# Selective scan, mixture-of-experts, attention and low-rank feed-forward layers over four batches

A Trainium2 kernel in Tile, and a series of changes to it. Each change is traced through the code, then its result is given.

`scan_layer` works through the batches and calls `between(b)`, which traces `tail_batch(b - 1)` for the previous batch, so that scan work and tail work can overlap. A tail batch runs `experts` and `combine` on the routing kept in `self.slots` and `self.place`, then `prologue`, `attention` and `last_layers`; `route` transposes a batch of `x1`, ranks its experts in `places` and scatters its tokens into `rows[b]`. The last batch runs in a second, larger room `wide`, and `second_layer_exact` runs only if a sum of exponentials exceeds `LIMIT`. SBUF tiles share slots by tag (in `NARROW`, five for "k4" and eight for "kw"), and PSUM banks share the tags "o" and "p" (in `NARROW_BANKS`, one bank and three). Tile derives the semaphores from the tiles' accesses, and `depend` adds explicit edges, such as each scatter into `rows` after the zero fill of `clear`.

## The inputs

The reference program's inputs, by name, type and shape:

~~~text
x: float32 [4, 384, 32, 32]
L0_conv_x_proj_weight: float32 [4, 44, 384]
L0_conv_dt_projs_weight: float32 [4, 384, 12]
L0_conv_dt_projs_bias: float32 [4, 384]
L0_conv_A_logs: float32 [1536, 16]
L0_conv_Ds: float32 [1536]
L0_conv_ln_weight: float32 [384]
L0_conv_ln_bias: float32 [384]
L0_ffn_gate_w: float32 [384, 4]
L0_ffn_gate_b: float32 [4]
L0_ffn_w1: float32 [4, 384, 1536]
L0_ffn_b1: float32 [4, 1536]
L0_ffn_w2: float32 [4, 1536, 384]
L0_ffn_b2: float32 [4, 384]
L1_conv_w_qkv: float32 [512, 384]
L1_conv_w_out: float32 [384, 512]
L1_conv_b_out: float32 [384]
L1_ffn_c_fc_1: float32 [1536, 32]
L1_ffn_c_fc_2: float32 [1, 12]
L1_ffn_c_proj_1: float32 [32, 1536]
L1_ffn_c_proj_2: float32 [12, 1]
~~~

## The kernel

This version passes the check below. Parts that the changes do not touch are left out, as marked.

~~~python
from contextlib import ExitStack, nullcontext
import numpy as np
import concourse.bass as bass
import concourse.tile as tile
from concourse import mybir
from concourse.masks import make_identity
F32 = mybir.dt.float32
I32 = mybir.dt.int32
AF = mybir.ActivationFunctionType
ALU = mybir.AluOpType
AX = mybir.AxisListType
PSUM = bass.MemoryType.PSUM
DRAM = bass.MemoryType.DRAM
P = 128
B = 4
D = 384
DC = D // P
HW = 32
L = HW * HW
HF = 512
NH = L // HF
KG = 4
ORDER = (0, 1, 3, 2)
NS = 16
R = 12
XD = R + 2 * NS
XA = P // 2
XP = XA + XD
NE = 4
TOP = 2
HID = 1536
FC = HID // P
SLOT = 256
NROW = (TOP * L // P + NE - 1) * P
NFULL = TOP * L // SLOT
NHALF = (NROW - NFULL * SLOT) // P
NSLOT = NFULL + NHALF
HEADS = 8
HD = 64
LIMIT = 1e30
INNER = HEADS * HD
MB = L // P
DB = 32
NB = D // DB
NJ = P // DB
NG = NS // NJ
KR = 32
KJ = D // KR
_COLS = [
# ... lines 50 to 58 left out
COL = {}
# ... lines 60 to 63 left out
NCOL = _at
NARROW = {"kw": 8, "k12": 2, "k4": 5, "got": 1, "bb": 2}
WIDE = {"kw": 10, "k12": 3, "k4": 4, "got": 2, "bb": 2}
EXACT = {"kw": 4, "k12": 2, "k4": 4, "got": 2}
FORWARD = 20000
NARROW_BANKS = {"o": 1, "p": 3}
WIDE_BANKS = {"o": 2, "p": 6}
class Room:
    def __init__(self, tc, ctx, name, bufs):
        self.tc, self.name, self.bufs = tc, name, bufs
        self.sb = ctx.enter_context(tc.tile_pool(name=name, bufs=1, reuse_waits="tile"))
    def open_banks(self, ctx, banks):
        self.banks = banks
        self.ps = ctx.enter_context(
            self.tc.tile_pool(name=self.name + "_ps", bufs=1, space=PSUM, reuse_waits="tile")
        )
    def tile(self, shape, tag, name):
        return self.sb.tile(shape, F32, tag=tag, name=name, bufs=self.bufs.get(tag, 1))
    def bank(self, tag, name):
        return self.ps.tile([P, HF], F32, tag=tag, name=name, bufs=self.banks[tag])
def halves(i):
    return slice(i * HF, (i + 1) * HF)
class Body:
    def __init__(self, ctx, tc, a):
        self.tc, self.nc, self.a = tc, tc.nc, a
        nc = self.nc
        const = ctx.enter_context(tc.tile_pool(name="const", bufs=1))
        self.const = const
        nc.scalar.preload_act_table_set("natural_log_exp_and_others")
        self.cols = const.tile([P, NCOL], F32, tag="cols", name="cols")
        nc.scalar.dma_start(out=self.cols, in_=a["cols"])
        self.ident = const.tile([P, P], F32, tag="ident", name="ident")
        make_identity(nc, self.ident)
        self.ones = const.tile([P, P], F32, tag="ones", name="ones")
        nc.gpsimd.memset(self.ones, 1.0)
        self.eps5 = const.tile([P, 1], F32, tag="eps5", name="eps5")
        nc.gpsimd.memset(self.eps5, 1e-5)
        self.eps6 = const.tile([P, 1], F32, tag="eps6", name="eps6")
        nc.gpsimd.memset(self.eps6, 1e-6)
        self.minus1 = const.tile([P, 1], F32, tag="minus1", name="minus1")
        nc.gpsimd.memset(self.minus1, -1.0)
        self.c2mean = const.tile([P, 1], F32, tag="c2mean", name="c2mean")
# ... lines 106 to 108 left out
    def exp_again(self, ins):
        with self.tc.issue_after(ins), self.tc.high_priority():
            self.nc.scalar.preload_act_table_set("natural_log_exp_and_others")
    def inverse_root(self, out, var, eps, scale=1.0):
        self.nc.scalar.activation(out, var, AF.Ln, bias=eps, scale=scale)
        self.nc.scalar.activation(out, out, AF.Exp, scale=-0.5)
    def col(self, name, i):
        at = COL[name][0] + i
        return self.cols[:, at : at + 1]
    def layernorm(self, src, dst, eps, psum, work, parts=range(NH)):
        nc = self.nc
        for i in parts:
            sl = halves(i)
            mean = psum.tile([P, HF], F32, tag="ps", name="ln_mean")
# ... lines 123 to 129 left out
            for c in range(DC):
                sq = work.tile([P, HF], F32, tag="k2", name="ln_sq", bufs=6)
                nc.scalar.activation(sq, dst[:, c, sl], AF.Square)
                sqs.append(sq)
            var = psum.tile([P, HF], F32, tag="ps", name="ln_var")
# ... lines 135 to 139 left out
    def scan_layer(self, x1, between):
        nc, tc, a = self.nc, self.tc, self.a
        with ExitStack() as ctx:
            wp = ctx.enter_context(tc.tile_pool(name="s_w", bufs=1))
            work = ctx.enter_context(tc.tile_pool(name="s_work", bufs=1))
            dram = ctx.enter_context(tc.tile_pool(name="s_dram", bufs=3, space=DRAM))
            dap = ctx.enter_context(tc.tile_pool(name="s_da", bufs=2, space=PSUM))
            psum = ctx.enter_context(tc.tile_pool(name="s_ps", bufs=2, space=PSUM))
            wx = wp.tile([P, DC, KG // 2, XP], F32, tag="wx", name="wx")
            nc.scalar.dma_start(out=wx, in_=a["wx"].rearrange("(c p) k m -> p c k m", p=P))
            nega = wp.tile([P, KG * NB * NG], F32, tag="nega", name="nega")
# ... lines 151 to 153 left out
            dsum = wp.tile([P, DC], F32, tag="dsum", name="dsum")
# ... lines 155 to 158 left out
            sel = wp.tile([P, DB], F32, tag="sel", name="sel")
# ... lines 160 to 162 left out
            def start(b):
                x = work.tile([P, DC, L], F32, tag="u", name="u")
                src = a["x"][b].rearrange("(c p) l -> p c l", p=P)
                if b > 0:
                    nc.sync.dma_start(out=x, in_=src)
                    self.layernorm(x, x, self.eps6, psum, work)
                    return x
                for i in range(NH):
                    nc.sync.dma_start(out=x[:, :, halves(i)], in_=src[:, :, halves(i)])
                self.layernorm(x, x, self.eps6, psum, work, parts=[0])
                return x
            def finish(b, y, i):
                self.layernorm(y, y, self.eps5, psum, work, parts=[i])
                for c in range(DC):
# ... lines 177 to 181 left out
                    x = work.tile([P, HF], F32, tag="k2", name="x", bufs=6)
# ... lines 183 to 201 left out
            for n, unit in enumerate(units):
# ... lines 203 to 211 left out
                if n % NH == 0:
                    carry = wp.tile([P, NB * NG], F32, tag=f"carry{n // NH % 2}", name="carry")
                if k == 0 and i == 0:
                    y = work.tile([P, DC, L], F32, tag="y", name="y")
                for c in range(DC):
                    acc = psum.tile([P, HF], F32, tag="ps", name="acc")
# ... lines 218 to 239 left out
    def project(self, unit, u, wx, work, dram, psum, made):
# ... lines 241 to 244 left out
        def rows_of(c):
            if by_cols:
                return u[:, c, :].rearrange("p (h w) -> p h w", h=HW)[:, :, w]
            return u[:, c, halves(i)]
        def to_rows(ap):
            return ap.rearrange("p (w h) -> p h w", h=HW) if by_cols else ap
        def part(c):
            if by_cols:
                return u[:, c, :].rearrange("p (h w) -> p w h", h=HW)[:, w, :]
            return u[:, c, halves(i)]
        def split(ap):
            return ap.rearrange("p (w h) -> p w h", h=HW) if by_cols else ap
        def k2(name, shape=(P, HF)):
            return work.tile([*shape], F32, tag="k2", name=name, bufs=6)
# ... lines 259 to 261 left out
        if k < KG // 2:
            ps = psum.tile([P, HF], F32, tag="ps", name="xd_ps")
# ... lines 264 to 269 left out
            both = dram.tile([XP, HF], F32, tag=f"both{k}{i}", name="both")
# ... lines 271 to 279 left out
        for g in range(NG):
            bc = work.tile([P, 2, HF], F32, tag="bcs", name="bcs", bufs=5)
# ... lines 282 to 286 left out
        dd = dram.tile([2, D, HF], F32, tag="dd", name="dd")
        made += [bcs, dd]
        yield
        def begin(c):
            ps = psum.tile([P, HF], F32, tag="ps", name="dt_ps")
# ... lines 292 to 310 left out
        def behind(engine):
            if self.place_behind is None:
                return nullcontext()
            return self.tc.issue_after(self.place_behind[engine])
# ... lines 315 to 332 left out
    def chunk(self, unit, first, c, fed, carry, nega, sel, acc, work, dap):
# ... lines 334 to 337 left out
        for q in range(NJ // 2):
            pair = []
            at = c * P + q * 2 * DB
            for s in range(2):
                t = work.tile([P, 2, HF], F32, tag="dtr", name="dtr", bufs=7)
# ... lines 343 to 349 left out
        def run(ap):
            return ap[:, ::-1] if k >= 2 else ap
        last = 0 if k >= 2 else HF - 1
        for g in range(NG):
            bc = bcs[g]
            out = []
            for q in range(NJ // 2):
                bx = work.tile([P, 2, HF], F32, tag="bx", name="bx", bufs=6)
# ... lines 358 to 362 left out
                for j in range(2):
                    block = c * NJ + 2 * q + j
                    col = (k * NB + block) * NG + g
                    da = dap.tile([P, HF], F32, tag="da", name="da")
# ... lines 367 to 369 left out
                    hold = carry[:, at + j : at + j + 1]
                    h = bx[:, j, :] if q == 0 else da
                    nc.vector.tensor_tensor_scan(
                        run(h), run(da), run(bx[:, j, :]), 0.0 if first else hold,
                        ALU.mult, ALU.add,
                    )
                    if q == 1:
                        if first:
                            nc.vector.tensor_copy(hold, h[:, last : last + 1])
                        dve = nc.vector.tensor_mul(bx[:, j, :], h, cg).ins
                if q == 0:
                    if first:
                        for j in range(2):
                            nc.vector.tensor_copy(
# ... lines 384 to 396 left out
            self.place_behind = {"pool": pool, "dve": dve}
            yield
    def open_tail(self, ctx):
        nc, tc, a = self.nc, self.tc, self.a
        self.dram = ctx.enter_context(tc.tile_pool(name="t_dram", bufs=1, space=DRAM))
        self.x2 = [
            self.dram.tile([L, D], F32, tag=f"x2_{b}", name=f"x2_{b}") for b in range(B)
        ]
        self.sums = self.const.tile(
            [P, B, HEADS // 2, MB * 2, NH], F32, tag="sums", name="sums"
        )
        return Room(tc, ctx, "t", NARROW)
    def tail_batch(self, b, x1, room):
        if b == 0:
            self.moe_consts(room)
            self.route(b, x1, room)
        xc = self.first_layer(b, room)
        self.second_layer(b, xc, room, lambda: b + 2 < B and self.route(b + 1, x1, room))
    def first_layer(self, b, room):
        self.experts(b, self.slots, room)
        with self.tc.high_priority(offset=FORWARD):
            xt, xn = self.combine(b, *self.place, room)
            return self.prologue(xt, xn, room)
    def second_layer(self, b, xc, room, between):
        att = self.attention(xc, self.sums[:, b], room)
        between()
        with self.tc.high_priority(offset=FORWARD):
            self.last_layers(b, att, room)
    def overflow(self, room):
        nc = self.nc
        flag = self.const.tile([1, 1], I32, tag="flag", name="flag")
        top = room.tile([P, 1], "top", "top")
        nc.vector.tensor_reduce(
            top, self.sums.rearrange("p b t m i -> p (b t m i)"), AX.X, ALU.max
        )
        ps = room.bank("p", "top_ps")
        nc.tensor.matmul(ps[:1, :P], top, self.ident, start=True, stop=True)
        nc.vector.tensor_reduce(top[:1, :], ps[:1, :P], AX.X, ALU.max)
        nc.vector.tensor_scalar(flag, top[:1, :], LIMIT, None, op0=ALU.is_gt)
        return flag
    def tokens(self, b):
        return self.x2[b].rearrange("(m p) d -> p m d", p=P)
    def stats(self, xt, eps, room):
        nc = self.nc
        st = room.tile([P, MB, 6], "st", "st")
        mv = room.tile([P, MB, 2], "mv", "mv")
        rstd = room.tile([P, MB], "rstd", "rstd")
        for m in range(MB):
            nc.vector.bn_stats(st[:, m, :], xt[:, m, :])
            nc.vector.bn_aggr(mv[:, m, :], st[:, m, :])
        self.inverse_root(rstd, mv[:, :, 1], eps)
        return mv[:, :, 0], rstd
    def less_mean(self, mean, rstd, room, tag):
        less = room.tile([P, MB], tag, "less")
        ps = room.bank("p", "less_ps")[:, :MB]
        self.nc.scalar.copy(ps, rstd)
        self.nc.vector.scalar_tensor_tensor(less, mean, -1.0, ps, op0=ALU.mult, op1=ALU.mult)
        return less
    def moe_consts(self, room):
        nc, a, wp = self.nc, self.a, self.const
        turn = wp.tile([P, DC, P + NE], F32, tag="turn", name="turn")
        wg = turn[:, :, P:]
        nc.sync.dma_start(out=wg, in_=a["wg"].rearrange("(c p) e -> p c e", p=P))
        for c in range(DC):
            nc.vector.tensor_copy(turn[:, c, :P], self.ident)
        ps = room.bank("p", "wg_ps")
        for c in range(DC):
            nc.tensor.matmul(ps[:, :NE], self.ones, wg[:, c, :], start=(c == 0), stop=(c == DC - 1))
        for c in range(DC):
            nc.vector.scalar_tensor_tensor(
                wg[:, c, :], ps[:, :NE], -1.0 / D, wg[:, c, :], op0=ALU.mult, op1=ALU.add
            )
        self.turn = turn
        bg = wp.tile([P, NE], F32, tag="bg", name="bg")
        nc.sync.dma_start(out=bg, in_=a["bg"].partition_broadcast(P))
        self.bg = bg
        def count(name, shape, pattern, base=0, channel=0):
            i = wp.tile([P, *shape], I32, tag=name, name=name + "_i")
            nc.gpsimd.iota(i, pattern=pattern, base=base, channel_multiplier=channel)
            f = i.bitcast(F32)
            nc.vector.tensor_copy(f, i)
            return f
        before = count("before", [P], [[1, P]], channel=-1)
        nc.vector.tensor_scalar(before, before, 0.0, None, op0=ALU.is_gt)
        self.before = before
        lower = count("lower", [NE, NE], [[1, NE], [-1, NE]])
        nc.vector.tensor_scalar(lower, lower, 0.0, None, op0=ALU.is_gt)
        self.lower = lower
        self.full = count("full", [L // P], [[P, L // P]])
        self.slot_at = count("slot_at", [NSLOT], [[1, NSLOT]])
        size = NROW
        self.zero = wp.tile([P, P], F32, tag="zero", name="zero")
        nc.gpsimd.memset(self.zero, 0.0)
        self.rows, self.made = [], []
        for b in range(B):
            self.rows.append(self.dram.tile([size, D], F32, tag=f"rows{b}", name=f"rows{b}"))
            self.made.append(self.dram.tile([size, D], F32, tag=f"made{b}", name=f"made{b}"))
    def clear(self, b):
        nc = self.nc
        self.zeroed = []
        for at in range(0, NROW, P):
            ins = nc.sync.dma_start(
                out=self.rows[b][at : at + P, :].rearrange("p (c d) -> p c d", c=DC),
                in_=self.zero.unsqueeze(1).to_broadcast([P, DC, P]),
            ).ins
            self.depend(ins, self.under_way[b])
            self.zeroed.append(ins)
    def depend(self, later, earlier):
        self.tc.add_manual_dep(
            later, earlier.name,
            mybir.DependencyInfo(mybir.DependencyClass.Sync, mybir.DependencyReason.DATA),
            reason="order",
        )
    def route(self, b, x1, room):
        self.clear(b)
        with self.tc.high_priority(offset=FORWARD):
            self.place, self.slots = self.spread(b, x1, room)
    def spread(self, b, x1, room):
        nc = self.nc
        src = x1[b].rearrange("(c p) l -> p c l", p=P)
        st = room.tile([P, MB, 6], "r_st", "st")
        mv = room.tile([P, MB, 2], "r_mv", "mv")
        rstd = room.tile([P, MB], "r_rstd", "rstd")
        sc = room.tile([P, MB, NE], "sc", "sc")
        def evict(ps, xt, sc):
            ps = ps[:, :, : DC * (P + NE)].rearrange("p o (c e) -> p o c e", c=DC)
            nc.scalar.copy(xt.rearrange("p o (c e) -> p o c e", c=DC), ps[:, :, :, :P])
            nc.vector.tensor_reduce(
                sc, ps[:, :, :, P:].rearrange("p o c e -> p o e c"), AX.X, ALU.add
            )
        for m in [*range(MB // 2, MB, 2), *range(0, MB // 2, 2)]:
            x = room.tile([P, DC, 2 * P], "k4", "x")
            nc.sync.dma_start(out=x, in_=src[:, :, m * P : (m + 2) * P])
            xt = room.tile([P, 2, D], "k4", "xt")
            for o in range(2):
                ps = room.bank("p", "tt_ps")
                cols = slice(o * P, (o + 1) * P)
                for c in range(DC):
                    nc.tensor.matmul(
                        ps[:, c * (P + NE) : (c + 1) * (P + NE)], x[:, c, cols], self.turn[:, c, :],
                        start=True, stop=True,
                    )
                evict(ps.unsqueeze(1), xt[:, o : o + 1, :], sc[:, m + o : m + o + 1, :])
            for o in range(2):
                nc.vector.bn_stats(st[:, m + o, :], xt[:, o, :])
                nc.vector.bn_aggr(mv[:, m + o, :], st[:, m + o, :])
            nc.sync.dma_start(out=self.tokens(b)[:, m : m + 2, :], in_=xt)
        self.inverse_root(rstd, mv[:, :, 1], self.eps5)
        nc.vector.tensor_mul(sc, sc, rstd.unsqueeze(2).to_broadcast([P, MB, NE]))
        nc.vector.tensor_add(sc, sc, self.bg.unsqueeze(1).to_broadcast([P, MB, NE]))
        less = self.less_mean(mv[:, :, 0], rstd, room, "r_less")
        pos, gate, expert = self.places(sc, room)
        placed = []
        for m in range(MB):
            if m % 2 == 0:
                xt = room.tile([P, 2, D], "k4", "xt")
                nc.sync.dma_start(out=xt, in_=self.tokens(b)[:, m : m + 2, :])
            nc.scalar.activation(
                xt[:, m % 2, :], xt[:, m % 2, :], AF.Identity,
                bias=less[:, m : m + 1], scale=rstd[:, m : m + 1],
            )
            for k in range(TOP):
                put = nc.gpsimd.indirect_dma_start(
                    out=self.rows[b][:, :],
                    out_offset=bass.IndirectOffsetOnAxis(ap=pos[:, k, m : m + 1], axis=0),
                    in_=xt[:, m % 2, :], in_offset=None,
                ).ins
                for other in placed:
                    self.tc.declare_no_dep(put, other, reason="rows of different tokens")
                for other in self.zeroed:
                    self.depend(put, other)
                placed.append(put)
        return (pos, gate), (expert, placed)
    def places(self, sc, room):
        nc = self.nc
        nt = MB
        area = room.bank("o", "places")
        used_up = [0]
        def small(shape):
            lo = used_up[0]
            used_up[0] = lo + int(np.prod(shape[1:]))
            letters = "abcd"[: len(shape) - 1]
            return area[:, lo : used_up[0]].rearrange(
                f"p ({' '.join(letters)}) -> p {' '.join(letters)}",
                **dict(zip(letters, shape[1:])),
            )
        def over(v):
            return v.unsqueeze(2).to_broadcast([P, nt, NE])
# ... lines 585 to 595 left out
        above = room.tile(shape, "g_above", "g_above")
# ... lines 597 to 601 left out
        rank = room.tile([P, nt, NE], "g_rank", "g_rank")
# ... lines 603 to 605 left out
        for k in range(TOP):
            nc.vector.tensor_scalar(chosen[:, k], number, float(k), None, op0=ALU.is_equal)
        nc.vector.tensor_scalar(rank, number, float(TOP), None, op0=ALU.is_lt)
        nc.vector.tensor_mul(prob, prob, rank)
        nc.vector.tensor_reduce(red, prob, AX.X, ALU.add)
        nc.vector.tensor_scalar_add(red, red, 1e-9)
        part = room.tile([P, nt], "g_red", "g_red")
        nc.vector.reciprocal(part, red)
        nc.vector.tensor_mul(sc, prob, over(part))
        ps = room.bank("p", "cnt_ps")
        n = nt * NE
        flat = rank.rearrange("p m e -> p (m e)")
# ... lines 618 to 621 left out
        run = room.tile([P, nt, NE], "g_run", "g_run")
# ... lines 623 to 628 left out
        need = room.tile([P, NE, ns], "g_need", "g_need")
# ... lines 630 to 634 left out
        blocks = room.tile([P, NE], "g_blocks", "g_blocks")
# ... lines 636 to 640 left out
        first = room.tile([P, 2, NE + 1], "g_first", "g_first")
# ... lines 642 to 645 left out
        more = room.tile([P, 1], "g_more", "g_more")
# ... lines 647 to 649 left out
        full, back = room.tile([P, NE], "g_full", "g_full"), small([P, NE])
# ... lines 651 to 665 left out
        ends = room.tile([P, nt, NE], "g_ends", "g_ends")
# ... lines 667 to 674 left out
        row = room.tile([P, nt, NE], "g_row", "g_row")
        nc.vector.tensor_add(row, at, ends)
        pick = room.tile([P, 2, TOP, nt, NE], "g_pick", "g_pick")
# ... lines 678 to 685 left out
        pos = room.sb.tile([P, TOP, nt], I32, tag="g_pos", name="g_pos", bufs=2)
        nc.vector.tensor_copy(pos, picked[:, 0])
        def later(n, before, name):
            flags = room.tile([P, n, NE - 1], "g_" + name, "g_" + name)
            nc.vector.tensor_tensor(
                flags, self.slot_at[:, :n].unsqueeze(2).to_broadcast([P, n, NE - 1]),
                before[:, 1:NE].unsqueeze(1).to_broadcast([P, n, NE - 1]), op=ALU.is_ge,
            )
            return flags
        ef = room.tile([P, NSLOT], "g_ef", "g_ef")
# ... lines 696 to 698 left out
        half = room.tile([P, 2, NHALF], "g_half", "g_half")
# ... lines 700 to 707 left out
        expert = room.sb.tile([P, NSLOT], I32, tag="g_expert", name="g_expert", bufs=2)
        nc.vector.tensor_copy(expert, ef)
        weight = room.tile([P, TOP, nt], "g_weight", "g_weight")
        nc.vector.tensor_copy(weight, picked[:, 1])
        return pos, weight, expert
    def experts(self, b, routed, room):
# ... lines 714 to 718 left out
        def fetch(s):
# ... lines 720 to 723 left out
            bb = room.tile([P, FC + D], "bb", "bb")
            nc.sync.dma_start(out=bb, in_=a["bb"][one].rearrange("e p x -> (e p) x"))
            w1, w2 = [], []
            for q in range(nw):
                w = room.tile([P, DC, wf * P], "kw", "w1")
# ... lines 729 to 734 left out
            for q in range(nw):
                w = room.tile([P, wf, D], "kw", "w2")
# ... lines 737 to 743 left out
        def extent(s):
            full = min(s, NFULL)
            return full * SLOT + (s - full) * P, SLOT if s < NFULL else P
        def gather(s):
            at, size = extent(s)
            xs = room.tile([P, size // P, D], "k4", "xs")
# ... lines 750 to 754 left out
            xc = room.tile([P, DC, size], "k4", "xc")
# ... lines 756 to 767 left out
        for s in range(NSLOT):
            w1, w2, bb = weights
            at, size = extent(s)
            hs = room.tile([P, FC, size], "k12", "hs")
# ... lines 772 to 787 left out
            y = room.tile([P, size // P, D], "k4", "y")
            for t in range(size // P):
                out = room.bank("o", "y_ps")
                for f in range(FC):
                    nc.tensor.matmul(
# ... lines 793 to 795 left out
                nc.vector.tensor_add(y[:, t, :], out[:, :D], bb[:, FC:])
            queue = nc.sync if s + 1 < NSLOT else nc.scalar
            queue.dma_start(
                out=made[at : at + size, :].rearrange("(t p) d -> p t d", p=P), in_=y
            )
    def combine(self, b, pos, gate, room):
        nc = self.nc
        xt = room.tile([P, MB, D], "k12", "xt")
        nc.sync.dma_start(out=xt, in_=self.tokens(b))
        diag = []
        for k in range(TOP):
            d = room.tile([P, MB, P], "k4", "diag")
            nc.gpsimd.tensor_mul(
                d, self.ident.unsqueeze(1).to_broadcast([P, MB, P]),
                gate[:, k, :].unsqueeze(2).to_broadcast([P, MB, P]),
            )
            diag.append(d)
        got = []
        for m in range(MB):
            got.append(room.tile([P, TOP, D], "kw", "got"))
            for k in range(TOP):
                nc.gpsimd.indirect_dma_start(
                    out=got[m][:, k, :], out_offset=None, in_=self.made[b][:, :],
                    in_offset=bass.IndirectOffsetOnAxis(ap=pos[:, k, m : m + 1], axis=0),
                )
        for m in range(MB):
            ps = room.bank("p", "w_ps")[:, :D]
            for k in range(TOP):
                nc.tensor.matmul(
                    ps, diag[k][:, m, :], got[m][:, k, :], start=(k == 0), stop=(k == TOP - 1)
                )
            nc.vector.tensor_add(xt[:, m, :], xt[:, m, :], ps)
        nc.sync.dma_start(out=self.tokens(b), in_=xt)
        return xt, [got[m][:, 0, :] for m in range(MB)]
    def prologue(self, xt, xn, room):
        nc = self.nc
        mean, rstd = self.stats(xt, self.eps6, room)
        less = self.less_mean(mean, rstd, room, "less")
        for m in range(MB):
            nc.scalar.activation(
                xn[m], xt[:, m, :], AF.Identity, bias=less[:, m : m + 1], scale=rstd[:, m : m + 1]
            )
        xc = room.tile([P, DC, L], "k12", "xc")
        for i in range(NH):
            for c in range(DC):
                ps = room.bank("p", "tc_ps")
                for j in range(HF // P):
                    nc.tensor.transpose(
                        ps[:, j * P : (j + 1) * P], xn[i * (HF // P) + j][:, c * P : (c + 1) * P],
                        self.ident,
                    )
                nc.scalar.copy(xc[:, c, halves(i)], ps)
        return xc
    def attention(self, xc, sums, room):
        nc, a = self.nc, self.a
        def project(t):
            wq = room.tile([P, DC, P], "got", "wqkv")
            nc.sync.dma_start(
                out=wq, in_=a["wqkv"][:, t * P : (t + 1) * P].rearrange("(c p) e -> p c e", p=P)
            )
            w = room.tile([P, L], "kw", "w")
            for i in range(NH):
                ps = room.bank("p", "w_ps")
                for c in range(DC):
                    nc.tensor.matmul(
                        ps, wq[:, c, :], xc[:, c, halves(i)], start=(c == 0), stop=(c == DC - 1)
                    )
                nc.scalar.copy(w[:, halves(i)], ps)
            vt = room.tile([P, MB, P], "kw", "vt")
            for i in range(NH):
                ps = room.bank("p", "v_ps")
                for j in range(HF // P):
                    m = i * (HF // P) + j
                    nc.tensor.transpose(
                        ps[:, j * P : (j + 1) * P], w[:, m * P : (m + 1) * P], self.ident
                    )
                nc.scalar.copy(
                    vt[:, i * (HF // P) : (i + 1) * (HF // P), :].rearrange("p m e -> p (m e)"), ps
                )
            return w, vt
        def scores(t, w, i, j, before):
            ex = room.tile([P, 2, HF], "k4", "ex")
            banks, done = [room.bank("p", "s_ps") for _ in range(2)], []
            for o, ps in enumerate(banks):
                rows = slice(o * HD, (o + 1) * HD)
                ins = nc.tensor.matmul(
                    ps, w[rows, j * P : (j + 1) * P], w[rows, halves(i)], start=True, stop=True
                ).ins
                if o == 0 and before is not None:
                    self.depend(ins, before)
            for o, ps in enumerate(banks):
                done.append(nc.scalar.activation(
                    ex[:, o, :], ps, AF.Exp, scale=HD**-0.5,
                    accum_out=sums[:, t, 2 * j + o, i : i + 1],
                ).ins)
            return ex, done
        def divide(t, att):
            inv = room.tile([P, 2 * MB], "inv", "inv")
            nc.vector.tensor_reduce(inv, sums[:, t], AX.X, ALU.add)
            nc.vector.reciprocal(inv, inv)
            for i in range(NH):
                ps = room.bank("p", "bc_ps")
                for j in range(HF // P):
                    m = i * (HF // P) + j
                    for o in range(2):
                        at = 2 * m + o
                        nc.tensor.matmul(
                            ps[o * HD : (o + 1) * HD, j * P : (j + 1) * P],
                            inv[:, at : at + 1].to_broadcast([P, HD]), self.ident,
                            start=True, stop=True,
                        )
                nc.vector.tensor_mul(att[:, halves(i)], att[:, halves(i)], ps)
        steps = [(t, i, j) for t in range(HEADS // 2) for i in range(NH) for j in range(MB)]
        made = [project(0)]
        ahead = scores(0, made[0][0], 0, 0, None)
        atts = []
        for n, (t, i, j) in enumerate(steps):
            ex, (early, last) = ahead
            if i == 0 and j == 0:
                atts.append(room.tile([P, L], "kw", "att"))
                if t + 1 < HEADS // 2:
                    made.append(project(t + 1))
            if n + 1 < len(steps):
                t2, i2, j2 = steps[n + 1]
                ahead = scores(t2, made[t2][0], i2, j2, early)
            if j == 0:
                out = room.bank("o", "o_acc")
            for o in range(2):
                cols = slice(o * HD, (o + 1) * HD)
# ... lines 925 to 927 left out
                ).ins
                if o == 0:
                    self.depend(ins, last)
            if j == MB - 1:
                nc.scalar.copy(atts[t][:, halves(i)], out)
                if i == NH - 1:
                    divide(t, atts[t])
        return atts
    def last_layers(self, b, att, room):
        nc, a = self.nc, self.a
        nq = P // KR
        nt = INNER // P
        wa = room.tile([P, nt - 1, D], "kw", "wa")
        nc.sync.dma_start(out=wa, in_=a["wa"].rearrange("p (t d) -> p t d", d=D))
        wb = room.tile([P, 2, D], "kw", "wb")
        nc.sync.dma_start(out=wb, in_=a["wb"].rearrange("p (t d) -> p t d", d=D))
        wc = room.tile([P, 3, D], "kw", "wc")
        nc.sync.dma_start(out=wc, in_=a["wc"].rearrange("p (t d) -> p t d", d=D))
        wz = wb[:, 1, :]
        nc.vector.tensor_scalar(wz, wz, self.c2mean, None, op0=ALU.subtract)
        fc1 = wc[:, 0, :].rearrange("p (q m) -> p q m", m=P)
        pj1 = wc[:, 1, :].rearrange("p (f r) -> p f r", r=KR)
# ... lines 950 to 955 left out
        x2 = room.tile([P, DC, L], "k12", "x2")
        zs = []
        for i in range(NH):
            part = []
            for m in range(i * (HF // P), (i + 1) * (HF // P), 2):
                part.append(room.tile([P, 2, D], "k4", "xt"))
                nc.sync.dma_start(out=part[-1], in_=self.tokens(b)[:, m : m + 2, :])
            for c in range(DC):
                ps = room.bank("p", "o_ps")
                chunk = slice(c * P, (c + 1) * P)
                for t in range(nt):
                    w = wa[:, t, chunk] if t < nt - 1 else wb[:, 0, chunk]
                    nc.tensor.matmul(ps, w, att[t][:, halves(i)], start=(t == 0), stop=False)
                for j in range(HF // P):
                    nc.tensor.matmul(
# ... lines 971 to 975 left out
                )
            mean = room.bank("p", "x2_mean")
            for c in range(DC):
                nc.tensor.matmul(
                    mean, self.ones, x2[:, c, halves(i)], start=(c == 0), stop=(c == DC - 1)
                )
            sq = room.tile([P, DC, HF], "k12", "x2_sq")
            for c in range(DC):
# ... lines 984 to 986 left out
                nc.scalar.activation(sq[:, c, :], sq[:, c, :], AF.Square)
            zp = room.bank("p", "z_ps")
            for c in range(DC):
                nc.tensor.matmul(
                    zp, wz[:, c * P : (c + 1) * P], x2[:, c, halves(i)],
                    start=(c == 0), stop=(c == DC - 1),
                )
            var = room.bank("p", "x2_var")
            for c in range(DC):
                nc.tensor.matmul(var, self.ones, sq[:, c, :], start=(c == 0), stop=(c == DC - 1))
            z = room.tile([P, HF], "k4", "z")
            self.inverse_root(z, var, self.eps5, scale=1.0 / D)
            nc.vector.tensor_mul(z, z, zp)
            zs.append(z)
        ng = 6
        def hidden(i, at):
            hs = room.tile([P, ng, HF], "k12", "hs")
            early = None
            for f in range(at, at + ng, 2):
                banks = [room.bank("p", "h_ps") for _ in range(2)]
                for o, ps in enumerate(banks):
                    rows = slice((f + o) % nq * KR, ((f + o) % nq + 1) * KR)
                    ins = nc.tensor.matmul(
                        ps, fc1[rows, (f + o) // nq, :], zs[i][rows, :], start=True, stop=True
                    ).ins
                    if o == 0 and early is not None:
                        self.depend(ins, early)
                done = [
                    nc.scalar.copy(hs[:, f - at + o, :], ps).ins for o, ps in enumerate(banks)
                ]
                early = done[0]
            self.exp_again(nc.scalar.activation(hs, hs, AF.Gelu).ins)
            return hs
        for i in range(NH):
            out = room.bank("o", "f_acc")
            for at in range(0, FC, ng):
                hs = hidden(i, at)
                for f in range(at, at + ng):
# ... lines 1025 to 1028 left out
            y = room.tile([P, HF], "k4", "fy")
            nc.vector.tensor_copy(y, out)
            for c in range(DC):
                ps = room.bank("p", "fo_ps")
                nc.tensor.matmul(ps, pj2[:, c * P : (c + 1) * P], y, start=True, stop=True)
                o = room.tile([P, HF], "k4", "out")
                nc.vector.tensor_add(o, ps, x2[:, c, halves(i)])
                nc.sync.dma_start(out=a["out"][b][c * P : (c + 1) * P, halves(i)], in_=o)
    def second_layer_exact(self):
        nc, tc, a = self.nc, self.tc, self.a
        with ExitStack() as ctx:
            wp = ctx.enter_context(tc.tile_pool(name="e_w", bufs=1))
            work = ctx.enter_context(tc.tile_pool(name="e_work", bufs=2))
            self.wqkv = wp.tile([P, DC, INNER], F32, tag="wqkv", name="wqkv")
            nc.sync.dma_start(out=self.wqkv, in_=a["wqkv"].rearrange("(c p) e -> p c e", p=P))
            vt = wp.tile([P, MB, HEADS // 2, 2, P], F32, tag="vt", name="vt")
# ... lines 1045 to 1047 left out
            for b in range(B):
                xc = work.tile([P, DC, L], F32, tag="xc", name="xc", bufs=1)
                att = work.tile([P, HEADS // 2, L], F32, tag="att", name="att", bufs=1)
                with ExitStack() as part:
                    room = Room(tc, part, f"e{b}", EXACT)
                    room.open_banks(part, NARROW_BANKS)
                    xt = room.tile([P, MB, D], "k12", "xt")
                    nc.sync.dma_start(out=xt, in_=self.tokens(b))
                    xn = [xt[:, m, :] for m in range(MB)]
                    nc.vector.tensor_copy(xc, self.prologue(xt, xn, room))
                with ExitStack() as part:
                    psum = part.enter_context(tc.tile_pool(name=f"e{b}_a", bufs=2, space=PSUM))
                    self.attention_exact(xc, att, work, psum)
                with ExitStack() as part:
                    room = Room(tc, part, f"e{b}_", EXACT)
                    room.open_banks(part, NARROW_BANKS)
                    self.last_layers(b, [att[:, t, :] for t in range(HEADS // 2)], room)
    def attention_exact(self, xn, att, work, psum):
        nc, wqkv, vt = self.nc, self.wqkv, self.vt
        for m in range(MB):
            ps = psum.tile([P, HEADS // 2, 2, HD], F32, tag="p", name="v_ps")
# ... lines 1069 to 1075 left out
        def project(t):
            wk = [work.tile([HD + 1, L], F32, tag="wk", name="wk", bufs=3) for _ in range(2)]
            wq = [work.tile([HD + 1, L], F32, tag="wq", name="wq", bufs=3) for _ in range(2)]
            for o in range(2):
                nc.gpsimd.memset(wk[o][HD:, :], 1.0)
            for i in range(NH):
                ps = psum.tile([P, HF], F32, tag="p", name="w_ps")
                for c in range(DC):
                    nc.tensor.matmul(
                        ps, wqkv[:, c, t * P : (t + 1) * P], xn[:, c, halves(i)],
                        start=(c == 0), stop=(c == DC - 1),
                    )
                for o in range(2):
                    rows = ps[o * HD : (o + 1) * HD, :]
                    nc.vector.tensor_copy(wk[o][:HD, halves(i)], rows)
                    nc.scalar.mul(wq[o][:HD, halves(i)], rows, HD**-0.5)
            return list(zip(wk, wq))
        def maxima(wk, wq):
            neg = work.tile([P, MB], F32, tag="neg", name="neg")
            for j in range(MB):
                ps = psum.tile([P, L], F32, tag="s", name="max_ps")
# ... lines 1097 to 1102 left out
            for i in range(NH):
                ps = psum.tile([P, HF], F32, tag="p", name="row_ps")
# ... lines 1105 to 1111 left out
        def weigh(h, wk, wq):
            out = psum.tile([P, L], F32, tag="o", name="o_acc", bufs=1)
            def weights(j):
                ps = psum.tile([P, L], F32, tag="s", name="s_ps")
                for i in range(NH):
                    nc.tensor.matmul(
                        ps[:, halves(i)], wk[:, j * P : (j + 1) * P], wq[:, halves(i)],
                        start=True, stop=True,
                    )
                ex = work.tile([P, L], F32, tag="k4", name="ex", bufs=8)
                nc.scalar.activation(ex, ps, AF.Exp)
                return ex
            ahead = weights(0)
            for j in range(MB):
# ... lines 1126 to 1128 left out
                for i in range(NH):
# ... lines 1130 to 1132 left out
                    )
            own = slice(0, HD) if h % 2 == 0 else slice(HD, P)
            sums = slice(HD, P) if h % 2 == 0 else slice(0, HD)
            inv = work.tile([P, L], F32, tag="inv", name="inv", bufs=1)
            nc.vector.reciprocal(inv[own, :], out[sums, :])
            nc.vector.tensor_mul(att[own, h // 2, :], out[own, :], inv[own, :])
        pending = None
        for t in range(HEADS // 2):
            for o, (wk, wq) in enumerate(project(t)):
                maxima(wk, wq)
                if pending is not None:
                    weigh(*pending)
                pending = (2 * t + o, wk, wq)
        weigh(*pending)
def build(nc, a):
    with tile.TileContext(nc, schedule_with_timeline_sim=True) as tc, ExitStack() as ctx:
        body = Body(ctx, tc, a)
        dram = ctx.enter_context(tc.tile_pool(name="x1", bufs=1, space=DRAM))
        x1 = [dram.tile([D, L], F32, tag=f"x1_{b}", name=f"x1_{b}") for b in range(B)]
        with ExitStack() as tail:
            room = body.open_tail(tail)
            def between(b):
                if b > 0:
                    body.tail_batch(b - 1, x1, room)
            with ExitStack() as banks:
                room.open_banks(banks, NARROW_BANKS)
                body.scan_layer(x1, between)
                wide = Room(tc, tail, "w", WIDE)
                wide.open_banks(banks, NARROW_BANKS)
                body.route(B - 1, x1, wide)
                xc = body.first_layer(B - 1, wide)
            with ExitStack() as banks:
                wide.open_banks(banks, WIDE_BANKS)
                body.second_layer(B - 1, xc, wide, lambda: None)
                flag = body.overflow(wide)
        over = nc.values_load(flag[0:1, 0:1], min_val=0, max_val=1)
        with tc.If(over > 0):
            body.second_layer_exact()
def layouts(inputs):
    i = {k: np.asarray(v) for k, v in inputs.items()}
    def vec(v, lead):
        return np.moveaxis(v.reshape(*lead, P, -1), len(lead), 0).reshape(P, -1)
    packed = {
        "alog": np.ascontiguousarray(
# ... lines 1177 to 1199 left out
    arrays = {
# ... lines 1201 to 1208 left out
        "bb": np.concatenate(
            [
                i["L0_ffn_b1"].reshape(NE, FC, P).transpose(0, 2, 1),
                np.broadcast_to(i["L0_ffn_b2"][:, None, :], (NE, P, D)),
            ],
            axis=2,
# ... lines 1215 to 1217 left out
        "wb": np.concatenate(
            [wout[-1], np.tile(wz, (1, nq)).reshape(DC, P, P).transpose(1, 0, 2).reshape(P, -1)],
            axis=1,
        ),
        "wc": np.concatenate(
            [
                fc1.reshape(KR, FC // nq, nq, P).transpose(2, 0, 1, 3).reshape(P, -1),
                i["L1_ffn_c_proj_1"].T.reshape(FC, P, KR).transpose(1, 0, 2).reshape(P, -1),
                np.tile(eye.T, (nq, 1)),
# ... lines 1227 to 1231 left out
def kernel(**inputs):
# ... lines 1233 to 1236 left out
    a = {
        k: nc.dram_tensor(f"in_{k}", v.shape, mybir.dt.from_np(v.dtype), kind="ExternalInput").ap()
        for k, v in arrays.items()
    }
    a["out"] = nc.dram_tensor("out_0", (B, D, L), F32, kind="ExternalOutput").ap()
# ... lines 1242 to 1245 left out
~~~

## The check

Each version is built for the chip and then run in the instruction-level simulator with its race detector on. The run must end, and the outputs must be finite and agree with the reference within bounds. A version can fail by a data race (a PSUM bank conflict among them), a semaphore race, a deadlock, NaN or inf, wrong values, a read of memory that it has not written, or a refusal by the build. The simulator fills memory that was never written with NaN and refuses most reads of bytes that still belong to an earlier tile. Tile gives a tile its slot at its first write; tiles of one tag take their slots in the order in which the code first writes them, while other ready work may be reordered; a deadlock over slots is found when the kernel is built.

## Change 1, to the kernel above

~~~diff
--- before.py
+++ after.py
@@ -409,19 +409,22 @@
     def tail_batch(self, b, x1, room):
         if b == 0:
             self.moe_consts(room)
-            self.route(b, x1, room)
+            for step in self.route(b, x1, room):
+                step()
         xc = self.first_layer(b, room)
-        self.second_layer(b, xc, room, lambda: b + 2 < B and self.route(b + 1, x1, room))
+        self.second_layer(b, xc, room, self.route(b + 1, x1, room))
     def first_layer(self, b, room):
         self.experts(b, self.slots, room)
         with self.tc.high_priority(offset=FORWARD):
             xt, xn = self.combine(b, *self.place, room)
             return self.prologue(xt, xn, room)
     def second_layer(self, b, xc, room, between):
-        att = self.attention(xc, self.sums[:, b], room)
-        between()
+        first, second = between
+        att = self.attention(xc, self.sums[:, b], room, first if b == 1 else None)
+        if b == 1:
+            second()
         with self.tc.high_priority(offset=FORWARD):
-            self.last_layers(b, att, room)
+            self.last_layers(b, att, room, between if b == 0 else ())
     def overflow(self, room):
         nc = self.nc
         flag = self.const.tile([1, 1], I32, tag="flag", name="flag")
@@ -508,9 +511,17 @@
             reason="order",
         )
     def route(self, b, x1, room):
-        self.clear(b)
-        with self.tc.high_priority(offset=FORWARD):
-            self.place, self.slots = self.spread(b, x1, room)
+        def forward():
+            return nullcontext() if b == 1 else self.tc.high_priority(offset=FORWARD)
+        parts = self.spread(b, x1, room)
+        def first():
+            self.clear(b)
+            with forward():
+                next(parts)
+        def second():
+            with forward():
+                self.place, self.slots = next(parts)
+        return first, second
     def spread(self, b, x1, room):
         nc = self.nc
         src = x1[b].rearrange("(c p) l -> p c l", p=P)
@@ -541,6 +552,7 @@
                 nc.vector.bn_stats(st[:, m + o, :], xt[:, o, :])
                 nc.vector.bn_aggr(mv[:, m + o, :], st[:, m + o, :])
             nc.sync.dma_start(out=self.tokens(b)[:, m : m + 2, :], in_=xt)
+        yield
         self.inverse_root(rstd, mv[:, :, 1], self.eps5)
         nc.vector.tensor_mul(sc, sc, rstd.unsqueeze(2).to_broadcast([P, MB, NE]))
         nc.vector.tensor_add(sc, sc, self.bg.unsqueeze(1).to_broadcast([P, MB, NE]))
@@ -566,7 +578,7 @@
                 for other in self.zeroed:
                     self.depend(put, other)
                 placed.append(put)
-        return (pos, gate), (expert, placed)
+        yield (pos, gate), (expert, placed)
     def places(self, sc, room):
         nc = self.nc
         nt = MB
@@ -846,7 +858,7 @@
                     )
                 nc.scalar.copy(xc[:, c, halves(i)], ps)
         return xc
-    def attention(self, xc, sums, room):
+    def attention(self, xc, sums, room, between=None):
         nc, a = self.nc, self.a
         def project(t):
             wq = room.tile([P, DC, P], "got", "wqkv")
@@ -928,12 +940,14 @@
                 ).ins
                 if o == 0:
                     self.depend(ins, last)
+            if between is not None and n == len(steps) - MB:
+                between()
             if j == MB - 1:
                 nc.scalar.copy(atts[t][:, halves(i)], out)
                 if i == NH - 1:
                     divide(t, atts[t])
         return atts
-    def last_layers(self, b, att, room):
+    def last_layers(self, b, att, room, between=()):
         nc, a = self.nc, self.a
         nq = P // KR
         nt = INNER // P
@@ -998,6 +1012,8 @@
             self.inverse_root(z, var, self.eps5, scale=1.0 / D)
             nc.vector.tensor_mul(z, z, zp)
             zs.append(z)
+        for step in between:
+            step()
         ng = 6
         def hidden(i, at):
             hs = room.tile([P, ng, HF], "k12", "hs")
@@ -1159,11 +1175,12 @@
                 body.scan_layer(x1, between)
                 wide = Room(tc, tail, "w", WIDE)
                 wide.open_banks(banks, NARROW_BANKS)
-                body.route(B - 1, x1, wide)
+                for step in body.route(B - 1, x1, wide):
+                    step()
                 xc = body.first_layer(B - 1, wide)
             with ExitStack() as banks:
                 wide.open_banks(banks, WIDE_BANKS)
-                body.second_layer(B - 1, xc, wide, lambda: None)
+                body.second_layer(B - 1, xc, wide, (None, None))
                 flag = body.overflow(wide)
         over = nc.values_load(flag[0:1, 0:1], min_val=0, max_val=1)
         with tc.If(over > 0):
~~~

`route` now returns two steps split by a `yield` in `spread`, which run inside `last_layers` for batch 0 and in and after `attention` for batch 1. Two things are to be checked: whether the first step traced inside `attention` needs no bank of tag "o" while `o_acc` is open, and whether the "k4" slots suffice for the steps while both tiles of `zs` are held.

The hook fires at `n == len(steps) - MB`, 64 - 8 = 56, so j = 0. `o_acc` then holds the single "o" bank until the `nc.scalar.copy(atts[t][:, halves(i)], out)` of step 63. `first` runs `clear`, whose only instructions are DMAs, and `spread` up to the bare `yield`: small statistics tiles, "k4" tiles `x` and `xt`, and `tt_ps` of tag "p", which `evict` empties. `room.bank("o", "places")` lies behind the `yield`, and `second()` is called after `attention` has traced its last copy. No "o" request falls inside an open `o_acc`.

"k4" has five slots, and the two tiles of `zs` leave three. The first step uses one `x` and one `xt` per trip; `x` ends with the matmuls into `tt_ps`, `xt` with its DMA to `self.tokens(b)`. The second step uses one `xt` per two `m`, ended by four scatters. Across the hook in `attention` one slot is held, by the `ex` of step 57. None of these waits for a later "k4" tile.

Batches 0 and 3 run both steps in loops, batch 1 in `last_layers`, batch 2 around `attention`. Every `first_layer` finds its own routing.

Verdict: it passes the check.

Result: the version passed the check.

## Change 2, to the kernel above

~~~diff
--- before.py
+++ after.py
@@ -418,10 +418,9 @@
             xt, xn = self.combine(b, *self.place, room)
             return self.prologue(xt, xn, room)
     def second_layer(self, b, xc, room, between):
-        att = self.attention(xc, self.sums[:, b], room)
-        between()
+        att = self.attention(xc, self.sums[:, b], room, None)
         with self.tc.high_priority(offset=FORWARD):
-            self.last_layers(b, att, room)
+            self.last_layers(b, att, room, between if b == 0 else None)
     def overflow(self, room):
         nc = self.nc
         flag = self.const.tile([1, 1], I32, tag="flag", name="flag")
@@ -509,7 +508,7 @@
         )
     def route(self, b, x1, room):
         self.clear(b)
-        with self.tc.high_priority(offset=FORWARD):
+        with nullcontext() if b == 1 else self.tc.high_priority(offset=FORWARD):
             self.place, self.slots = self.spread(b, x1, room)
     def spread(self, b, x1, room):
         nc = self.nc
@@ -846,7 +845,7 @@
                     )
                 nc.scalar.copy(xc[:, c, halves(i)], ps)
         return xc
-    def attention(self, xc, sums, room):
+    def attention(self, xc, sums, room, between=None):
         nc, a = self.nc, self.a
         def project(t):
             wq = room.tile([P, DC, P], "got", "wqkv")
@@ -928,12 +927,14 @@
                 ).ins
                 if o == 0:
                     self.depend(ins, last)
+            if between is not None and n == len(steps) - MB:
+                between()
             if j == MB - 1:
                 nc.scalar.copy(atts[t][:, halves(i)], out)
                 if i == NH - 1:
                     divide(t, atts[t])
         return atts
-    def last_layers(self, b, att, room):
+    def last_layers(self, b, att, room, between=None):
         nc, a = self.nc, self.a
         nq = P // KR
         nt = INNER // P
@@ -998,6 +999,8 @@
             self.inverse_root(z, var, self.eps5, scale=1.0 / D)
             nc.vector.tensor_mul(z, z, zp)
             zs.append(z)
+        if between is not None:
+            between()
         ng = 6
         def hidden(i, at):
             hs = room.tile([P, ng, HF], "k12", "hs")
@@ -1018,7 +1021,7 @@
             self.exp_again(nc.scalar.activation(hs, hs, AF.Gelu).ins)
             return hs
         for i in range(NH):
-            out = room.bank("o", "f_acc")
+            out = room.bank("o" if between is None or i > 0 else "p", "f_acc")
             for at in range(0, FC, ng):
                 hs = hidden(i, at)
                 for f in range(at, at + ng):
~~~

The callback `between` moves from after `attention` into `last_layers`, guarded by `b == 0`, and that call's first `f_acc` takes tag "p". Two things are to be checked: whether three "p" banks suffice for `f_acc` together with the pairs of `h_ps`, and whether `rows`, `self.place` and `self.slots` are filled for each batch before `experts` and `combine` use them.

`f_acc` takes tag "p" only for batch 0 with i = 0. It gets its slot at its first matmul, after the first `hidden` has been traced, and keeps one of three banks until `nc.vector.tensor_copy(y, out)`. `hidden` opens `h_ps` two at a time, and each is emptied by `nc.scalar.copy` into `hs`. One plus two is three, and `fo_ps` comes only after `y`, so the banks suffice.

`rows[b]` is written only by `clear(b)` and by the scatters of `spread(b, ...)`, both reached through `route(b, ...)`. Batch 0 is routed in `tail_batch`, batch 1 by the callback in `last_layers` of batch 0, and batch 3 in `build`. Batch 2's call sits in the callback of `tail_batch(1)`. There `attention` receives `None`, and `between if b == 0 else None` gives `last_layers` `None` as well, so nobody calls it.

`tail_batch(2)` therefore starts `experts(2, self.slots, room)` on a `rows[2]` that holds no written byte, which the simulator fills with NaN. `self.slots` and `self.place` are also stale, from batch 1, but `experts` takes in the unwritten rows before `combine` uses the stale positions.

Verdict: it produces NaN or inf.

Result: the version produced NaN or inf.

~~~text
NonfiniteError: rows2_7755 has 98304 nan elements, 100%
~~~

## Change 3, on top of change 1

~~~diff
--- before.py
+++ after.py
@@ -1012,8 +1012,6 @@
             self.inverse_root(z, var, self.eps5, scale=1.0 / D)
             nc.vector.tensor_mul(z, z, zp)
             zs.append(z)
-        for step in between:
-            step()
         ng = 6
         def hidden(i, at):
             hs = room.tile([P, ng, HF], "k12", "hs")
@@ -1034,7 +1032,7 @@
             self.exp_again(nc.scalar.activation(hs, hs, AF.Gelu).ins)
             return hs
         for i in range(NH):
-            out = room.bank("o", "f_acc")
+            out = room.bank("p" if between and i == 0 else "o", "f_acc")
             for at in range(0, FC, ng):
                 hs = hidden(i, at)
                 for f in range(at, at + ng):
~~~

The loop that runs the steps of `between` leaves `last_layers`, and the first `f_acc` takes tag "p" when `between` is non-empty. Two things are to be checked: whether both steps of `route` still run for each batch before `first_layer` reads `self.slots` and `self.place`, and whether `f_acc` and two `h_ps` banks fit in the three "p" banks.

`route` does no work when called: it makes the generator `parts` and returns `first` and `second`. `clear(b)` and both `next(parts)` run only when those closures are called. For batch 0, `second_layer` passes `None` to `attention`, skips `second()` because `b == 1` is false, and hands the pair to `last_layers`. There the only remaining use of `between` is the truth test in `room.bank("p" if between and i == 0 else "o", "f_acc")`. The two closures made by `self.route(1, x1, room)` are never called.

`tail_batch(1)` then enters `first_layer(1, room)`, whose `experts` works from `rows[1]`. Neither the zero fill nor a scatter has touched that DRAM tile, so `experts` reads the simulator's NaN from it. `self.slots` and `self.place` still describe batch 0, a second fault, but their values are finite, and the unwritten rows are met in `experts`, ahead of `combine`.

The banks are in order: `f_acc` holds one "p" bank and the `h_ps` pair two, and `fo_ps` follows the copy into `y`. The non-finite data comes from the missing routing of batch 1.

Verdict: it produces NaN or inf.

Result: the version produced NaN or inf.

~~~text
NonfiniteError: rows1_7753 has 98304 nan elements, 100%
~~~

## Change 4, on top of change 1

~~~diff
--- before.py
+++ after.py
@@ -1034,7 +1034,7 @@
             self.exp_again(nc.scalar.activation(hs, hs, AF.Gelu).ins)
             return hs
         for i in range(NH):
-            out = room.bank("o", "f_acc")
+            out = room.bank("p" if between and i == 0 else "o", "f_acc")
             for at in range(0, FC, ng):
                 hs = hidden(i, at)
                 for f in range(at, at + ng):
~~~

In `last_layers`, the first `f_acc` takes a bank of tag "p" instead of "o" when `between` is non-empty. Two things are to be checked: whether `hidden` can keep taking pairs of `h_ps` while `f_acc` holds one of three "p" banks, and whether that bank is released by the copy into `y` without waiting on a later "p" tile such as `fo_ps`.

`between` is non-empty only for batch 0, so one `f_acc` moves. Its tile is `[P, HF]`, 512 fp32 values per partition, which the Trainium skill's page "PSUM — Partial Sum Buffer" gives as exactly one bank; no other accumulation group shares its written-bits. It takes a slot at its first matmul, after the first `hidden`, leaving two of three "p" banks. The second `hidden` opens `h_ps` in pairs, and every pair is emptied by two `nc.scalar.copy` calls into `hs`, which need no "p" bank. Each next pair can therefore start while `f_acc` is held.

The two calls of `hidden` cover FC = 12 blocks, six each. After the matmuls on them, `nc.vector.tensor_copy(y, out)` reads `f_acc` and ends it. `y` is a "k4" tile: the two of `zs` and `y` occupy at most three of five slots. `fo_ps` is written after `y` and reads it, so it waits on the copy and the copy never waits on it.

The second `f_acc` uses "o", whose earlier tile `places` ended with the routing steps. All slots turn over.

Verdict: it passes the check.

Result: the version passed the check.

## Change 5, on top of change 4

~~~diff
--- before.py
+++ after.py
@@ -419,12 +419,9 @@
             xt, xn = self.combine(b, *self.place, room)
             return self.prologue(xt, xn, room)
     def second_layer(self, b, xc, room, between):
-        first, second = between
-        att = self.attention(xc, self.sums[:, b], room, first if b == 1 else None)
-        if b == 1:
-            second()
+        att = self.attention(xc, self.sums[:, b], room)
         with self.tc.high_priority(offset=FORWARD):
-            self.last_layers(b, att, room, between if b == 0 else ())
+            self.last_layers(b, att, room, between if b < 2 else ())
     def overflow(self, room):
         nc = self.nc
         flag = self.const.tile([1, 1], I32, tag="flag", name="flag")
@@ -512,7 +509,7 @@
         )
     def route(self, b, x1, room):
         def forward():
-            return nullcontext() if b == 1 else self.tc.high_priority(offset=FORWARD)
+            return nullcontext() if 0 < b < B - 1 else self.tc.high_priority(offset=FORWARD)
         parts = self.spread(b, x1, room)
         def first():
             self.clear(b)
@@ -858,7 +855,7 @@
                     )
                 nc.scalar.copy(xc[:, c, halves(i)], ps)
         return xc
-    def attention(self, xc, sums, room, between=None):
+    def attention(self, xc, sums, room):
         nc, a = self.nc, self.a
         def project(t):
             wq = room.tile([P, DC, P], "got", "wqkv")
@@ -940,8 +937,6 @@
                 ).ins
                 if o == 0:
                     self.depend(ins, last)
-            if between is not None and n == len(steps) - MB:
-                between()
             if j == MB - 1:
                 nc.scalar.copy(atts[t][:, halves(i)], out)
                 if i == NH - 1:
~~~

Batch 1 now runs both steps of `route` inside `last_layers`, as batch 0 does, and `attention` loses its `between` hook. Two things are to be checked: whether the "k4" slots and the banks suffice for `spread` and `places` while `zs` is held in batch 1, and whether each batch's `self.place` and `self.slots` are set before its `first_layer`.

In `last_layers` the steps come after both `zs.append(z)`, so two of the five "k4" slots are held and three are free. The first step needs one `x` and one `xt` per trip, ended by the matmuls into `tt_ps` and by the DMA to `self.tokens(b)`. The second needs one `xt` per two `m`, ended by its four scatters. For the banks, batch 1's last `o_acc` was copied into `atts[t]` inside `attention`, so `places` gets the single "o" bank. `z_ps` was read by `nc.vector.tensor_mul(z, z, zp)`, and `tt_ps`, `less_ps` and `cnt_ps` pass through "p". The first `f_acc` then takes one "p" bank beside two `h_ps`.

`tail_batch(0)` loops over the steps for batch 0. `between if b < 2 else ()` runs batch 1's steps in batch 0 and batch 2's in batch 1, both ahead of the next `tail_batch`. The second `next(parts)` resumes at the bare `yield` and receives the pair yielded at the end of `spread`. For b = 2 the closures stay uncalled, and the loop in `build` routes batch 3 ahead of `first_layer(B - 1, wide)`. Each batch reads its own routing.

Verdict: it passes the check.

Result: the version passed the check.

## Change 6, on top of change 4

~~~diff
--- before.py
+++ after.py
@@ -419,12 +419,9 @@
             xt, xn = self.combine(b, *self.place, room)
             return self.prologue(xt, xn, room)
     def second_layer(self, b, xc, room, between):
-        first, second = between
-        att = self.attention(xc, self.sums[:, b], room, first if b == 1 else None)
-        if b == 1:
-            second()
+        att = self.attention(xc, self.sums[:, b], room)
         with self.tc.high_priority(offset=FORWARD):
-            self.last_layers(b, att, room, between if b == 0 else ())
+            self.last_layers(b, att, room, between if b < 2 else ())
     def overflow(self, room):
         nc = self.nc
         flag = self.const.tile([1, 1], I32, tag="flag", name="flag")
@@ -512,7 +509,7 @@
         )
     def route(self, b, x1, room):
         def forward():
-            return nullcontext() if b == 1 else self.tc.high_priority(offset=FORWARD)
+            return nullcontext() if 0 < b < B - 1 else self.tc.high_priority(offset=FORWARD)
         parts = self.spread(b, x1, room)
         def first():
             self.clear(b)
@@ -858,7 +855,7 @@
                     )
                 nc.scalar.copy(xc[:, c, halves(i)], ps)
         return xc
-    def attention(self, xc, sums, room, between=None):
+    def attention(self, xc, sums, room):
         nc, a = self.nc, self.a
         def project(t):
             wq = room.tile([P, DC, P], "got", "wqkv")
@@ -940,8 +937,6 @@
                 ).ins
                 if o == 0:
                     self.depend(ins, last)
-            if between is not None and n == len(steps) - MB:
-                between()
             if j == MB - 1:
                 nc.scalar.copy(atts[t][:, halves(i)], out)
                 if i == NH - 1:
@@ -1175,12 +1170,11 @@
                 body.scan_layer(x1, between)
                 wide = Room(tc, tail, "w", WIDE)
                 wide.open_banks(banks, NARROW_BANKS)
-                for step in body.route(B - 1, x1, wide):
-                    step()
+                body.route(B - 1, x1, wide)
                 xc = body.first_layer(B - 1, wide)
             with ExitStack() as banks:
                 wide.open_banks(banks, WIDE_BANKS)
-                body.second_layer(B - 1, xc, wide, (None, None))
+                body.second_layer(B - 1, xc, wide, lambda: None)
                 flag = body.overflow(wide)
         over = nc.values_load(flag[0:1, 0:1], min_val=0, max_val=1)
         with tc.If(over > 0):
~~~

Batch 1 runs its `route` steps inside `last_layers`, `attention` loses its hook, and `build` calls `body.route` for the last batch without a loop over its result. Two things are to be checked: whether the "k4" slots suffice for batch 1's steps while `zs` is held, and whether `rows`, `self.place` and `self.slots` belong to batch `B - 1` when its `first_layer` runs.

Batch 1's steps run after both tiles of `zs` exist. These hold two of five "k4" slots; the first step turns over `x` and `xt`, the second one `xt` per two `m`, so three free slots are enough. Each tile ends with its own matmuls, DMA or scatters and waits for no later "k4" tile.

`route` itself only builds the generator `parts` and returns `first` and `second`; `clear(b)` and `spread`'s body start when those are called. `build` now has `body.route(B - 1, x1, wide)` as a bare statement, so the pair is dropped. The pair that `tail_batch(2)` made for batch 3 is not called either, because `between if b < 2 else ()` passes an empty tuple. Neither a zero fill nor a scatter ever writes `rows[3]`.

`first_layer(B - 1, wide)` then runs `experts` for batch 3 on that DRAM tile, and the simulator supplies NaN. `self.slots` and `self.place` still belong to batch 2, a second fault, yet their values are finite, and the unwritten rows enter in `experts`, ahead of `combine`. The `lambda: None` argument is harmless: for b = 3 it is not used.

Verdict: it produces NaN or inf.

Result: the version produced NaN or inf.

~~~text
NonfiniteError: rows3_7757 has 98304 nan elements, 100%
~~~
